# A change to a kernel

A Trainium2 kernel in Tile for eight cores. Each change is traced through the code before it is run; then its result is given, and at the end why.

## The inputs

From the reference program:

~~~python
kernel_name = 'mk_seq_preln_d1_jaxref_r8_2bed22'
~~~

The reference program's inputs, by name, type and shape, before any split over the cores:

~~~text
L0_attn_x: bfloat16 [2, 2048, 128]
L0_attn_in_proj_w: bfloat16 [128, 512]
L0_attn_conv_w: bfloat16 [256, 4]
L0_attn_conv_b: bfloat16 [256]
L0_attn_x_proj_w: bfloat16 [256, 40]
L0_attn_dt_proj_w: bfloat16 [8, 256]
L0_attn_dt_proj_b: bfloat16 [256]
L0_attn_A_log: bfloat16 [256, 16]
L0_attn_D: bfloat16 [256]
L0_attn_out_proj_w: bfloat16 [256, 128]
L0_attn_ln_g: bfloat16 [128]
L0_attn_ln_b: bfloat16 [128]
L0_ffn_centroids: bfloat16 [8, 128]
L0_ffn_gamma: bfloat16 [8, 128]
L0_ffn_beta: bfloat16 [8, 128]
L0_ffn_W1: bfloat16 [8, 512, 128]
L0_ffn_b1: bfloat16 [8, 512]
L0_ffn_W2: bfloat16 [8, 128, 512]
L0_ffn_b2: bfloat16 [8, 128]
~~~

## The kernel

This version passes the check below.

~~~python
from concourse import mybir
import concourse.bass as bass
F32 = mybir.dt.float32
BF = mybir.dt.bfloat16
U32 = mybir.dt.uint32
AF = mybir.ActivationFunctionType
OP = mybir.AluOpType
RG = [list(range(8))]
NCH = 4
TC = 512
TL = 64
PAD = 32
EPS = 1e-5
NEG = -1e30
def input_shard_spec():
    return {
        "L0_attn_dt_proj_w": (None, "core_b"),
        "L0_attn_dt_proj_b": ("core_b",),
        "L0_attn_A_log": ("core_b", "hbm"),
        "L0_attn_D": ("core_b",),
    }
def kernel(tc, ins, outs):
    nc = tc.nc
    V, S, G, PE, SY = nc.vector, nc.scalar, nc.gpsimd, nc.tensor, nc.sync
    I = {k[3:]: v[tuple(slice(None) for _ in v.shape)] for k, v in ins.items()}
    out = outs[0][:, :, :]
    from contextlib import ExitStack
    with ExitStack() as st:
        P = st.enter_context(tc.sbuf_pool(name="const", bufs=1))
        W = st.enter_context(tc.sbuf_pool(name="work", bufs=2))
        DR = st.enter_context(tc.tile_pool(name="dr", bufs=1, space=bass.MemoryType.DRAM))
        PJ = st.enter_context(tc.psum_pool(name="pj", bufs=2))
        YP = st.enter_context(tc.psum_pool(name="yp", bufs=1))
        TR = st.enter_context(tc.psum_pool(name="tr", bufs=1))
        HP = st.enter_context(tc.psum_pool(name="hp", bufs=3))
        MO = st.enter_context(tc.psum_pool(name="mo", bufs=1))
        pid = SY.partition_id()
        pida = S.partition_id()
        xt = P.tile([128, NCH, 128], BF, name="xt")
        xv = I["attn_x"].rearrange("b (c r t) d -> b r t c d", c=NCH, r=8)
        for b in range(2):
            SY.dma_start(out=xt[b * 64:(b + 1) * 64, :, :], in_=xv[b, bass.ds(pid, 1)].squeeze(0))
        bb = (pid >> 1) & 1
        bo = 1 - bb
        ab = (pida >> 1) & 1
        ao = 1 - ab
        ah = pida & 1
        wuz = P.tile([128, 3, 128], BF, name="wuz")
        ipw = I["attn_in_proj_w"].rearrange("c (z b d) -> c z b d", z=2, b=2)
        SY.dma_start(out=wuz[:, 0:2, :].unsqueeze(2), in_=ipw[:, :, bass.ds(bb, 1), :])
        SY.dma_start(out=wuz[:, 2:3, :], in_=ipw[:, 0, bass.ds(bo, 1), :])
        cwb = P.tile([128, 2, 512], BF, name="cwb")
        cwv = I["attn_conv_w"].rearrange("(b d) k -> b (d k)", b=2)
        SY.dma_start(out=cwb[:, 0, :], in_=cwv[bass.ds(bb, 1), :].broadcast_to((128, 512)))
        SY.dma_start(out=cwb[:, 1, :], in_=cwv[bass.ds(bo, 1), :].broadcast_to((128, 512)))
        rows = P.tile([32, 128], BF, name="rows")
        V.memset(rows[:], 0.0)
        cbv = I["attn_conv_b"].rearrange("(b d) -> b d", b=2)
        S.dma_start(out=rows[2:3, :], in_=cbv[bass.ds(ab, 1), :])
        S.dma_start(out=rows[3:4, :], in_=cbv[bass.ds(ao, 1), :])
        S.dma_start(out=rows[0:1, :], in_=I["attn_ln_g"].unsqueeze(0))
        S.dma_start(out=rows[1:2, :], in_=I["attn_ln_b"].unsqueeze(0))
        wx = P.tile([128, 2, 40], BF, name="wx")
        xpw = I["attn_x_proj_w"].rearrange("(b d) c -> b d c", b=2)
        S.dma_start(out=wx[:, 0:1, :], in_=xpw[bass.ds(ab, 1)].rearrange("b d c -> d b c"))
        S.dma_start(out=wx[:, 1:2, :], in_=xpw[bass.ds(ao, 1)].rearrange("b d c -> d b c"))
        SY.dma_start(out=rows[4:5, :], in_=I["attn_dt_proj_b"].unsqueeze(0))
        SY.dma_start(out=rows[5:6, :], in_=I["attn_D"].unsqueeze(0))
        SY.dma_start(out=rows[6:14, :], in_=I["ffn_gamma"][:, :])
        SY.dma_start(out=rows[14:22, :], in_=I["ffn_beta"][:, :])
        SY.dma_start(out=rows[22:30, :], in_=I["ffn_centroids"][:, :])
        alog = P.tile([128, 8], BF, name="alog")
        SY.dma_start(out=alog[:], in_=I["attn_A_log"][:, :])
        dtw = P.tile([16, 128], BF, name="dtw")
        SY.dma_start(out=dtw[0:8, :], in_=I["attn_dt_proj_w"][:, :])
        SY.dma_start(out=dtw[8:16, :], in_=I["attn_dt_proj_w"][:, :])
        wo = P.tile([128, 2, 128], BF, name="wo")
        SY.dma_start(out=wo[:], in_=I["attn_out_proj_w"].rearrange("(b d) m -> d b m", b=2))
        mb = P.tile([8, 8, 512], BF, name="mb")
        V.memset(mb[:], NEG)
        b2 = P.tile([8, 128], BF, name="b2")
        SY.dma_start(out=b2[:], in_=I["ffn_b2"][:, :])
        for e in range(8):
            SY.dma_start(out=mb[e:e + 1, e, :], in_=I["ffn_b1"][e:e + 1, :])
        w1r = P.tile([128, 32, 128], BF, name="w1r")
        SY.dma_start(out=w1r[:], in_=I["ffn_W1"].rearrange("e (k f) d -> f (e k) d", k=4))
        w2r = P.tile([128, 8, 512], BF, name="w2r")
        SY.dma_start(out=w2r[:], in_=I["ffn_W2"].rearrange("e d f -> d e f"))
        idf = P.tile([128, 128], F32, name="idf")
        idb = P.tile([128, 128], BF, name="idb")
        G.memset(idf[:], 1.0)
        G.affine_select(out=idf[:], in_=idf[:], compare_op=OP.is_equal, fill=0.0, base=0,
                        pattern=[[-1, 128]], channel_multiplier=1)
        V.tensor_copy(idb[:], idf[:])
        nh = P.tile([128, 8], F32, name="nh")
        G.memset(nh[:], -0.5)
        iot = P.tile([128, 8], F32, name="iot")
        iou = P.tile([128, 8], mybir.dt.int32, name="iou")
        G.iota(iou[:], pattern=[[1, 8]], base=0, channel_multiplier=0)
        V.tensor_copy(iot[:], iou[:])
        msk = P.tile([16, 1], F32, name="msk")
        G.memset(msk[:], -1.0)
        G.affine_select(out=msk[:], in_=msk[:], compare_op=OP.is_ge, fill=0.0, base=-8,
                        pattern=[[0, 1]], channel_multiplier=1)
        st6 = P.tile([128, NCH, 6], F32, name="st6")
        mv = P.tile([128, NCH, 2], F32, name="mv")
        for c in range(NCH):
            V.bn_stats(st6[:, c, :], xt[:, c, :])
        for c in range(NCH):
            V.bn_aggr(mv[:, c, :], st6[:, c, :])
        rs = P.tile([128, 2, NCH], F32, name="rs")
        V.tensor_scalar(rs[:, 0, :], mv[:, :, 1], 1.0 + EPS, EPS * EPS, OP.mult, OP.add)
        V.tensor_scalar(rs[:, 1, :], mv[:, :, 1], EPS, None, OP.add)
        rr = P.tile([128, 2, NCH], F32, name="rr")
        G.tensor_tensor(rr[:].rearrange("p a c -> p (a c)"), rs[:].rearrange("p a c -> p (a c)"), nh[:], OP.pow)
        xh = P.tile([128, NCH, 128], F32, name="xh")
        for c in range(NCH):
            V.tensor_scalar(xh[:, c, :], xt[:, c, :], mv[:, c, 0:1], rr[:, 0, c:c + 1], OP.subtract, OP.mult)
        pc = P.tile([128, 32], F32, name="pc")
        pps = TR.tile([128, 32], BF, name="pps", tag="tr")
        PE.transpose(pps[:], rows[:], idb[0:32, 0:32])
        V.tensor_copy(pc[:], pps[:])
        LNG, LNB, CB, DTB, DD = pc[:, 0:1], pc[:, 1:2], pc[:, 2:4], pc[:, 4:5], pc[:, 5:6]
        GAM, BET, CEN = pc[:, 6:14], pc[:, 14:22], pc[:, 22:30]
        wk = P.tile([128, 2, 4, 128], BF, name="wk")
        for s, src in ((0, 0), (1, 2)):
            V.tensor_tensor(wk[:, s, :, :], wuz[:, src, :].unsqueeze(1).broadcast_to((128, 4, 128)),
                            cwb[:, s, :].rearrange("p (d k) -> p k d", k=4), OP.mult)
        wxx = P.tile([128, 2, 32], BF, name="wxx")
        V.tensor_copy(wxx[:, :, 0:8], wx[:, :, 0:8])
        V.tensor_copy(wxx[:, :, 8:16], wx[:, :, 0:8])
        pidv = V.partition_id()
        vh = pidv & 1
        V.tensor_copy(wxx[:, :, 16:32].rearrange("p b (s n) -> p b s n", s=2),
                      wx[:, :, 8:40].rearrange("p b (s h n) -> p b s h n", s=2, h=2)[:, :, :, bass.ds(vh, 1), :].squeeze(3))
        am = P.tile([128, 8], F32, name="am")
        S.activation(am[:], alog[:], AF.Exp)
        V.tensor_scalar(am[:], am[:], -1.0, None, OP.mult)
        ddg = P.tile([128, 128], BF, name="ddg")
        dh = P.tile([128, 1], F32, name="dh")
        V.tensor_scalar(dh[:], DD, 0.5, None, OP.mult)
        V.tensor_scalar(ddg[:], idb[:], dh[:], None, OP.mult)
        xb = P.tile([128, PAD + NCH * TC], BF, name="xb")
        V.memset(xb[:, 0:PAD], 0.0)
        xs = P.tile([128, NCH, 2, 4, TL], BF, name="xs")
        with tc.collective(replica_groups=RG, shared_outs=[xb[:, PAD:]], sems=NCH) as cc:
            for c in range(NCH):
                tp = TR.tile([128, 128], F32, name="tp", tag="tr")
                PE.transpose(tp[:], xh[:, c, :], idf[:])
                V.tensor_scalar(xs[:, c], tp[:].rearrange("p (a t) -> p a t", a=2).unsqueeze(2).broadcast_to((128, 2, 4, TL)),
                                LNG, LNB, OP.mult, OP.add)
            for c in range(NCH):
                dst = xb[:, PAD + c * TC:PAD + (c + 1) * TC].rearrange("p (r t) -> p r t", r=8)
                inc = cc.remote_dma_broadcast_einops(dst, xs[:, c].rearrange("p a x t -> p (a x) t"), remote_sem=cc.sems[c],
                                                     rearrange="R p S f -> S p R f")
                cc.wait_inc(cc.sems[c], inc, acquire=[xb[:, PAD + c * TC:PAD + (c + 1) * TC]])
        xv1 = P.tile([128, NCH, 128], F32, name="xv1")
        for c in range(NCH):
            V.tensor_scalar(xv1[:, c, :], xt[:, c, :], mv[:, c, 0:1], rr[:, 1, c:c + 1], OP.subtract, OP.mult)
            G.tensor_tensor(xv1[:, c, :], xv1[:, c, :], xt[:, c, :], OP.add)
        uo = P.tile([128, NCH, TC], BF, name="uo")
        ux = P.tile([128, NCH, TC], BF, name="ux")
        zs = P.tile([128, NCH, TC], F32, name="zs")
        for c in range(NCH):
            for s, dst in ((0, uo), (1, ux)):
                ps = PJ.tile([128, TC], F32, name="ps", tag="pj")
                for k in range(4):
                    o = PAD + c * TC - 3 + k
                    PE.matmul(ps[:], wk[:, s, k, :], xb[:, o:o + TC], start=(k == 0), stop=(k == 3))
                S.activation(dst[:, c, :], ps[:], AF.Silu, bias=CB[:, s:s + 1])
        for c in range(NCH):
            ps = PJ.tile([128, TC], F32, name="ps", tag="pj")
            PE.matmul(ps[:], wuz[:, 1, :], xb[:, PAD + c * TC:PAD + (c + 1) * TC], start=True, stop=True)
            S.activation(zs[:, c, :], ps[:], AF.Silu)
        dbc = P.tile([32, NCH, TC], BF, name="dbc")
        dtk = P.tile([16, NCH, TC], BF, name="dtk")
        bc = []
        de = P.tile([128, NCH, TC], F32, name="de")
        du = P.tile([128, NCH, TC], BF, name="du")
        for c in range(NCH):
            ps = PJ.tile([32, TC], F32, name="psx", tag="pj")
            PE.matmul(ps[:], wxx[:, 0, :], uo[:, c, :], start=True, stop=False)
            PE.matmul(ps[:], wxx[:, 1, :], ux[:, c, :], start=False, stop=True)
            V.tensor_copy(dbc[:, c, :], ps[:])
            V.scalar_tensor_tensor(dtk[:, c, :], dbc[0:16, c, :], msk[:], ps[0:16, :], OP.mult, OP.add)
            bc.append(W.tile([128, 16, TC], BF, name="bc"))
            scr = DR.tile([16, TC], BF, name=f"scr{c}")
            SY.dma_start(out=scr[:], in_=dbc[16:32, c, :])
            for s in range(2):
                SY.dma_start(out=bc[c][:, s * 8:s * 8 + 8, :], in_=scr[s * 8:s * 8 + 8, :].unsqueeze(0).broadcast_to((128, 8, TC)))
            ps2 = PJ.tile([128, TC], F32, name="psd", tag="pj")
            PE.matmul(ps2[:], dtw[:], dtk[:, c, :], start=True, stop=True)
            S.activation(de[:, c, :], ps2[:], AF.Softplus, bias=DTB)
            V.tensor_tensor(du[:, c, :], de[:, c, :], uo[:, c, :], OP.mult)
        w1t = P.tile([128, 8, 512], BF, name="w1t")
        w2t = P.tile([128, 32, 128], BF, name="w2t")
        for e in range(8):
            t1 = TR.tile([128, 512], BF, name="t1", tag="tr")
            for k in range(4):
                PE.transpose(t1[:, k * 128:(k + 1) * 128], w1r[:, e * 4 + k, :], idb[:])
            nc.any.tensor_copy(w1t[:, e, :], t1[:])
            t2 = TR.tile([128, 512], BF, name="t2", tag="tr")
            for k in range(4):
                PE.transpose(t2[:, k * 128:(k + 1) * 128], w2r[:, e, k * 128:(k + 1) * 128], idb[:])
            nc.any.tensor_copy(w2t[:, e * 4:e * 4 + 4, :].rearrange("p k d -> p (k d)"), t2[:])
        ys = P.tile([128, NCH, 8, TL], BF, name="ys")
        yr = P.tile([128, NCH, 8, TL], BF, name="yr")
        fs_ = P.tile([128, NCH, 128], BF, name="fs_")
        fin = P.tile([128, NCH, 8, 128], BF, name="fin")
        ov = out.rearrange("b (c r t) d -> c b t r d", c=NCH, r=8)
        with tc.collective(replica_groups=RG, shared_outs=[yr[:], fin[:]], sems=2 * NCH) as cc:
            hprev = None
            for c in range(NCH):
                yp = YP.tile([128, TC], F32, name="yp")
                PE.matmul(yp[:], ddg[:], uo[:, c, :], start=True, stop=False)
                hcur = []
                for n in range(8):
                    da = W.tile([128, TC], F32, name="da", bufs=6)
                    db = W.tile([128, TC], BF, name="db", bufs=6)
                    h = W.tile([128, TC], BF, name="h", bufs=12)
                    q = W.tile([128, TC], BF, name="q", bufs=4)
                    S.activation(da[:], de[:, c, :], AF.Exp, scale=am[:, n:n + 1])
                    V.tensor_tensor(db[:], du[:, c, :], bc[c][:, n, :], OP.mult)
                    init = 0.0 if c == 0 else hprev[n][:, TC - 1:TC]
                    V.tensor_tensor_scan(h[:], da[:], db[:], init, OP.mult, OP.add)
                    G.tensor_tensor(q[:], h[:], bc[c][:, 8 + n, :], OP.mult)
                    PE.matmul(yp[:], idb[:], q[:], start=False, stop=(n == 7))
                    hcur.append(h)
                hprev = hcur
                V.tensor_tensor(ys[:, c].rearrange("p s t -> p (s t)"), yp[:], zs[:, c, :], OP.mult)
                inc = cc.remote_dma_broadcast_einops(yr[:, c], ys[:, c], remote_sem=cc.sems[c], rearrange="R p S f -> S p R f")
                cc.wait_inc(cc.sems[c], inc, acquire=[yr[:, c]])
                po = MO.tile([128, 128], F32, name="po", tag="mo")
                for a in range(2):
                    for k in range(4):
                        PE.matmul(po[a * 64:(a + 1) * 64, :], yr[:, c, 4 * a + k, :], wo[:, k // 2, :], start=(k == 0), stop=(k == 3))
                x1 = W.tile([128, 128], F32, name="x1")
                V.tensor_tensor(x1[:], po[:], xv1[:, c, :], OP.add)
                s6 = W.tile([128, 6], F32, name="s6")
                m2 = W.tile([128, 2], F32, name="m2")
                V.bn_stats(s6[:], x1[:])
                V.bn_aggr(m2[:], s6[:])
                r2 = W.tile([128, 2], F32, name="r2")
                V.tensor_scalar(r2[:, 0:1], m2[:, 1:2], 1.0 + EPS, EPS * EPS, OP.mult, OP.add)
                V.tensor_scalar(r2[:, 1:2], m2[:, 1:2], EPS, None, OP.add)
                r3 = W.tile([128, 2], F32, name="r3")
                G.tensor_tensor(r3[:], r2[:], nh[:, 0:2], OP.pow)
                f = W.tile([128, 128], F32, name="f")
                V.tensor_scalar(f[:], x1[:], m2[:, 0:1], r3[:, 1:2], OP.subtract, OP.mult)
                fb = W.tile([128, 128], BF, name="fb")
                V.tensor_scalar(fb[:], x1[:], m2[:, 0:1], r3[:, 0:1], OP.subtract, OP.mult)
                V.tensor_tensor(x1[:], x1[:], f[:], OP.add)
                tp = TR.tile([128, 128], F32, name="tpf", tag="tr")
                PE.transpose(tp[:], f[:], idf[:])
                fT = W.tile([128, 128], F32, name="fT")
                V.tensor_copy(fT[:], tp[:])
                sc = TR.tile([128, 8], F32, name="sc", tag="tr")
                PE.matmul(sc[:], fT[:], CEN, start=True, stop=True)
                scs = W.tile([128, 8], F32, name="scs")
                V.tensor_copy(scs[:], sc[:])
                mx = W.tile([128, 8], F32, name="mx")
                V.max(mx[:], scs[:])
                ix = W.tile([128, 8], U32, name="ix")
                V.max_index(ix[:], mx[:], scs[:])
                ixf = W.tile([128, 1], F32, name="ixf")
                V.tensor_copy(ixf[:], ix[:, 0:1])
                oh = W.tile([128, 8], BF, name="oh")
                V.tensor_scalar(oh[:], iot[:], ixf[:], None, OP.is_equal)
                al = W.tile([128, 1], F32, name="al")
                S.activation(al[:], mx[:, 0:1], AF.Exp, scale=-1.0)
                V.tensor_scalar(al[:], al[:], 1.0, None, OP.add)
                V.reciprocal(al[:], al[:])
                ohp = TR.tile([8, 128], BF, name="ohp", tag="tr")
                PE.transpose(ohp[:], oh[:], idb[:])
                ohT = W.tile([8, 128], BF, name="ohT")
                V.tensor_copy(ohT[:], ohp[:])
                fbp = TR.tile([128, 128], BF, name="fbp", tag="tr")
                PE.transpose(fbp[:], fb[:], idb[:])
                fbT = W.tile([128, 128], BF, name="fbT")
                V.tensor_copy(fbT[:], fbp[:])
                hd = W.tile([128, 32, 128], BF, name="hd")
                mo = MO.tile([128, 128], F32, name="mop", tag="mo")
                PE.matmul(mo[:], ohT[:], b2[:], start=True, stop=False)
                for e in range(8):
                    he = W.tile([128, 128], BF, name="he")
                    V.tensor_scalar(he[:], fbT[:], GAM[:, e:e + 1], BET[:, e:e + 1], OP.mult, OP.add)
                    hp = HP.tile([128, 4, 128], F32, name="hp")
                    for k in range(4):
                        PE.matmul(hp[:, k, :], w1t[:, e, k * 128:(k + 1) * 128], he[:], start=True, stop=False)
                        PE.matmul(hp[:, k, :], mb[:, e, k * 128:(k + 1) * 128], ohT[:], start=False, stop=True)
                    S.activation(hd[:, e * 4:e * 4 + 4, :], hp[:], AF.Relu)
                for j in range(32):
                    PE.matmul(mo[:], hd[:, j, :], w2t[:, j, :], start=False, stop=(j == 31))
                V.scalar_tensor_tensor(fs_[:, c, :], mo[:], al[:], x1[:], OP.mult, OP.add)
                inc = cc.remote_dma_broadcast_einops(fin[:, c], fs_[:, c], remote_sem=cc.sems[NCH + c], repeat="R p f -> S p R f")
                cc.wait_inc(cc.sems[NCH + c], inc, acquire=[fin[:, c]])
                for b in range(2):
                    SY.dma_start(out=ov[c, b], in_=fin[b * 64:(b + 1) * 64, c])
~~~

## The check

Each version is built for the chip and then run in the instruction-level simulator with its race detector on. The run must end, and the outputs must be finite and agree with the reference within bounds. A version can fail by a data race, a semaphore race, a deadlock, NaN or inf, wrong values, a read of memory that it has not written, or a refusal by the build. The simulator fills memory that was never written with NaN and refuses most reads of bytes that still belong to an earlier tile. Tile gives a tile its slot at its first write; tiles of one tag take their slots in the order in which the code first writes them, while other ready work may be reordered; a deadlock over slots is found when the kernel is built.

## Change 1, to the kernel above

~~~diff
--- before.py
+++ after.py
@@ -12,6 +12,7 @@
 PAD = 32
 EPS = 1e-5
 NEG = -1e30
+LOOK = 4
 def input_shard_spec():
     return {
         "L0_attn_dt_proj_w": (None, "core_b"),
@@ -29,22 +30,51 @@
         P = st.enter_context(tc.sbuf_pool(name="const", bufs=1))
         W = st.enter_context(tc.sbuf_pool(name="work", bufs=2))
         DR = st.enter_context(tc.tile_pool(name="dr", bufs=1, space=bass.MemoryType.DRAM))
-        PJ = st.enter_context(tc.psum_pool(name="pj", bufs=2))
+        PJ = st.enter_context(tc.psum_pool(name="pj", bufs=3))
         YP = st.enter_context(tc.psum_pool(name="yp", bufs=1))
         TR = st.enter_context(tc.psum_pool(name="tr", bufs=1))
-        HP = st.enter_context(tc.psum_pool(name="hp", bufs=3))
+        HP = st.enter_context(tc.psum_pool(name="hp", bufs=2))
         MO = st.enter_context(tc.psum_pool(name="mo", bufs=1))
+        xb = P.tile([128, PAD + NCH * TC], BF, name="xb")
+        wt = P.tile([128, 8, 1024], BF, name="wt")
+        ys = P.tile([128, NCH, 8, TL], BF, name="ys")
+        yr = P.tile([128, NCH, 8, TL], BF, name="yr")
+        fs_ = P.tile([128, NCH, 128], BF, name="fs_")
+        fin = P.tile([128, NCH, 8, 128], BF, name="fin")
+        st.enter_context(tc.manual_schedule())
+        cc = st.enter_context(tc.collective(replica_groups=RG, shared_outs=[xb[:, PAD:], wt[:], yr[:], fin[:]], sems=3 * NCH + 1))
+        SX, SW, SYR, SF = cc.sems[0:NCH], cc.sems[NCH], cc.sems[NCH + 1:2 * NCH + 1], cc.sems[2 * NCH + 1:3 * NCH + 1]
+        idf = P.tile([128, 128], F32, name="idf")
+        G.memset(idf[:], 1.0)
+        G.affine_select(out=idf[:], in_=idf[:], compare_op=OP.is_equal, fill=0.0, base=0,
+                        pattern=[[-1, 128]], channel_multiplier=1)
+        nh = P.tile([128, 8], F32, name="nh")
+        G.memset(nh[:], -0.5)
+        iot = P.tile([128, 8], F32, name="iot")
+        iou = P.tile([128, 8], mybir.dt.int32, name="iou")
+        G.iota(iou[:], pattern=[[1, 8]], base=0, channel_multiplier=0)
+        msk = P.tile([16, 1], F32, name="msk")
+        G.memset(msk[:], -1.0)
+        G.affine_select(out=msk[:], in_=msk[:], compare_op=OP.is_ge, fill=0.0, base=-8,
+                        pattern=[[0, 1]], channel_multiplier=1)
         pid = SY.partition_id()
         pida = S.partition_id()
         xt = P.tile([128, NCH, 128], BF, name="xt")
         xv = I["attn_x"].rearrange("b (c r t) d -> b r t c d", c=NCH, r=8)
-        for b in range(2):
-            SY.dma_start(out=xt[b * 64:(b + 1) * 64, :, :], in_=xv[b, bass.ds(pid, 1)].squeeze(0))
+        SY.dma_start(out=xt[0:64, :, :], in_=xv[0, bass.ds(pid, 1)].squeeze(0))
+        S.dma_start(out=xt[64:128, :, :], in_=xv[1, bass.ds(pida, 1)].squeeze(0))
         bb = (pid >> 1) & 1
         bo = 1 - bb
         ab = (pida >> 1) & 1
         ao = 1 - ab
-        ah = pida & 1
+        rowa = P.tile([4, 128], BF, name="rowa")
+        rows = P.tile([32, 128], BF, name="rows")
+        V.memset(rows[:], 0.0)
+        cbv = I["attn_conv_b"].rearrange("(b d) -> b d", b=2)
+        S.dma_start(out=rowa[0:1, :], in_=I["attn_ln_g"].unsqueeze(0))
+        S.dma_start(out=rowa[1:2, :], in_=I["attn_ln_b"].unsqueeze(0))
+        S.dma_start(out=rowa[2:3, :], in_=cbv[bass.ds(ab, 1), :])
+        S.dma_start(out=rowa[3:4, :], in_=cbv[bass.ds(ao, 1), :])
         wuz = P.tile([128, 3, 128], BF, name="wuz")
         ipw = I["attn_in_proj_w"].rearrange("c (z b d) -> c z b d", z=2, b=2)
         SY.dma_start(out=wuz[:, 0:2, :].unsqueeze(2), in_=ipw[:, :, bass.ds(bb, 1), :])
@@ -53,55 +83,40 @@
         cwv = I["attn_conv_w"].rearrange("(b d) k -> b (d k)", b=2)
         SY.dma_start(out=cwb[:, 0, :], in_=cwv[bass.ds(bb, 1), :].broadcast_to((128, 512)))
         SY.dma_start(out=cwb[:, 1, :], in_=cwv[bass.ds(bo, 1), :].broadcast_to((128, 512)))
-        rows = P.tile([32, 128], BF, name="rows")
-        V.memset(rows[:], 0.0)
-        cbv = I["attn_conv_b"].rearrange("(b d) -> b d", b=2)
-        S.dma_start(out=rows[2:3, :], in_=cbv[bass.ds(ab, 1), :])
-        S.dma_start(out=rows[3:4, :], in_=cbv[bass.ds(ao, 1), :])
-        S.dma_start(out=rows[0:1, :], in_=I["attn_ln_g"].unsqueeze(0))
-        S.dma_start(out=rows[1:2, :], in_=I["attn_ln_b"].unsqueeze(0))
         wx = P.tile([128, 2, 40], BF, name="wx")
         xpw = I["attn_x_proj_w"].rearrange("(b d) c -> b d c", b=2)
-        S.dma_start(out=wx[:, 0:1, :], in_=xpw[bass.ds(ab, 1)].rearrange("b d c -> d b c"))
-        S.dma_start(out=wx[:, 1:2, :], in_=xpw[bass.ds(ao, 1)].rearrange("b d c -> d b c"))
+        SY.dma_start(out=wx[:, 0:1, :], in_=xpw[bass.ds(bb, 1)].rearrange("b d c -> d b c"))
+        SY.dma_start(out=wx[:, 1:2, :], in_=xpw[bass.ds(bo, 1)].rearrange("b d c -> d b c"))
+        alog = P.tile([128, 8], BF, name="alog")
+        S.dma_start(out=alog[:], in_=I["attn_A_log"][:, :])
         SY.dma_start(out=rows[4:5, :], in_=I["attn_dt_proj_b"].unsqueeze(0))
         SY.dma_start(out=rows[5:6, :], in_=I["attn_D"].unsqueeze(0))
+        dtw = P.tile([16, 128], BF, name="dtw")
+        SY.dma_start(out=dtw[0:8, :], in_=I["attn_dt_proj_w"][:, :])
+        SY.dma_start(out=dtw[8:16, :], in_=I["attn_dt_proj_w"][:, :])
         SY.dma_start(out=rows[6:14, :], in_=I["ffn_gamma"][:, :])
         SY.dma_start(out=rows[14:22, :], in_=I["ffn_beta"][:, :])
         SY.dma_start(out=rows[22:30, :], in_=I["ffn_centroids"][:, :])
-        alog = P.tile([128, 8], BF, name="alog")
-        SY.dma_start(out=alog[:], in_=I["attn_A_log"][:, :])
-        dtw = P.tile([16, 128], BF, name="dtw")
-        SY.dma_start(out=dtw[0:8, :], in_=I["attn_dt_proj_w"][:, :])
-        SY.dma_start(out=dtw[8:16, :], in_=I["attn_dt_proj_w"][:, :])
+        w1r = P.tile([128, 4, 128], BF, name="w1r")
+        SY.dma_start(out=w1r[:], in_=I["ffn_W1"][bass.ds(pid, 1)].squeeze(0).rearrange("(k f) d -> f k d", k=4))
+        w2r = P.tile([128, 512], BF, name="w2r")
+        SY.dma_start(out=w2r[:], in_=I["ffn_W2"][bass.ds(pid, 1)].squeeze(0))
         wo = P.tile([128, 2, 128], BF, name="wo")
         SY.dma_start(out=wo[:], in_=I["attn_out_proj_w"].rearrange("(b d) m -> d b m", b=2))
-        mb = P.tile([8, 8, 512], BF, name="mb")
-        V.memset(mb[:], NEG)
-        b2 = P.tile([8, 128], BF, name="b2")
-        SY.dma_start(out=b2[:], in_=I["ffn_b2"][:, :])
-        for e in range(8):
-            SY.dma_start(out=mb[e:e + 1, e, :], in_=I["ffn_b1"][e:e + 1, :])
-        w1r = P.tile([128, 32, 128], BF, name="w1r")
-        SY.dma_start(out=w1r[:], in_=I["ffn_W1"].rearrange("e (k f) d -> f (e k) d", k=4))
-        w2r = P.tile([128, 8, 512], BF, name="w2r")
-        SY.dma_start(out=w2r[:], in_=I["ffn_W2"].rearrange("e d f -> d e f"))
-        idf = P.tile([128, 128], F32, name="idf")
+        b2 = P.tile([128, 128], BF, name="b2")
+        V.memset(b2[:], 0.0)
+        SY.dma_start(out=b2[0:8, :], in_=I["ffn_b2"][:, :])
+        b1t = P.tile([8, 512], BF, name="b1t")
+        SY.dma_start(out=b1t[:], in_=I["ffn_b1"][:, :])
         idb = P.tile([128, 128], BF, name="idb")
-        G.memset(idf[:], 1.0)
-        G.affine_select(out=idf[:], in_=idf[:], compare_op=OP.is_equal, fill=0.0, base=0,
-                        pattern=[[-1, 128]], channel_multiplier=1)
+        wrm = P.tile([128, 512], BF, name="wrm")
+        V.memset(wrm[:], 0.0)
         V.tensor_copy(idb[:], idf[:])
-        nh = P.tile([128, 8], F32, name="nh")
-        G.memset(nh[:], -0.5)
-        iot = P.tile([128, 8], F32, name="iot")
-        iou = P.tile([128, 8], mybir.dt.int32, name="iou")
-        G.iota(iou[:], pattern=[[1, 8]], base=0, channel_multiplier=0)
-        V.tensor_copy(iot[:], iou[:])
-        msk = P.tile([16, 1], F32, name="msk")
-        G.memset(msk[:], -1.0)
-        G.affine_select(out=msk[:], in_=msk[:], compare_op=OP.is_ge, fill=0.0, base=-8,
-                        pattern=[[0, 1]], channel_multiplier=1)
+        def warm(k):
+            for _ in range(k):
+                w = PJ.tile([128, 512], F32, name="wps", tag="pj")
+                PE.matmul(w[:], wrm[:, 0:128], wrm[:], start=True, stop=True)
+        warm(8)
         st6 = P.tile([128, NCH, 6], F32, name="st6")
         mv = P.tile([128, NCH, 2], F32, name="mv")
         for c in range(NCH):
@@ -111,17 +126,34 @@
         rs = P.tile([128, 2, NCH], F32, name="rs")
         V.tensor_scalar(rs[:, 0, :], mv[:, :, 1], 1.0 + EPS, EPS * EPS, OP.mult, OP.add)
         V.tensor_scalar(rs[:, 1, :], mv[:, :, 1], EPS, None, OP.add)
+        rq = P.tile([128, 2, NCH], F32, name="rq")
+        S.activation(rq[:], rs[:], AF.Sqrt)
         rr = P.tile([128, 2, NCH], F32, name="rr")
-        G.tensor_tensor(rr[:].rearrange("p a c -> p (a c)"), rs[:].rearrange("p a c -> p (a c)"), nh[:], OP.pow)
+        V.reciprocal(rr[:], rq[:])
         xh = P.tile([128, NCH, 128], F32, name="xh")
+        pa = P.tile([128, 4], F32, name="pa")
+        pps0 = TR.tile([128, 4], BF, name="pps0", tag="tr")
+        PE.transpose(pps0[:], rowa[:], idb[0:4, 0:4])
+        V.tensor_copy(pa[:], pps0[:])
+        LNG, LNB, CB = pa[:, 0:1], pa[:, 1:2], pa[:, 2:4]
+        xs = P.tile([128, NCH, 2, 4, TL], BF, name="xs")
         for c in range(NCH):
             V.tensor_scalar(xh[:, c, :], xt[:, c, :], mv[:, c, 0:1], rr[:, 0, c:c + 1], OP.subtract, OP.mult)
-        pc = P.tile([128, 32], F32, name="pc")
-        pps = TR.tile([128, 32], BF, name="pps", tag="tr")
-        PE.transpose(pps[:], rows[:], idb[0:32, 0:32])
-        V.tensor_copy(pc[:], pps[:])
-        LNG, LNB, CB, DTB, DD = pc[:, 0:1], pc[:, 1:2], pc[:, 2:4], pc[:, 4:5], pc[:, 5:6]
-        GAM, BET, CEN = pc[:, 6:14], pc[:, 14:22], pc[:, 22:30]
+        for c in range(NCH):
+            tp = PJ.tile([128, 128], F32, name="tp", tag="pj")
+            PE.transpose(tp[:], xh[:, c, :], idf[:])
+            src = tp[:].rearrange("p (a t) -> p a t", a=2).unsqueeze(2).broadcast_to((128, 2, 4, TL))
+            if c % 2 == 0:
+                V.tensor_scalar(xs[:, c], src, LNG, LNB, OP.mult, OP.add)
+            else:
+                S.activation(xs[:, c], src, AF.Identity, scale=LNG, bias=LNB)
+            dst = xb[:, PAD + c * TC:PAD + (c + 1) * TC].rearrange("p (r t) -> p r t", r=8)
+            inc = cc.remote_dma_broadcast_einops(dst, xs[:, c].rearrange("p a x t -> p (a x) t"), remote_sem=SX[c],
+                                                 rearrange="R p S f -> S p R f")
+            cc.wait_inc(SX[c], inc, acquire=[xb[:, PAD + c * TC:PAD + (c + 1) * TC]])
+        V.memset(xb[:, 0:PAD], 0.0)
+        am = P.tile([128, 8], F32, name="am")
+        S.activation(am[:], alog[:], AF.Exp)
         wk = P.tile([128, 2, 4, 128], BF, name="wk")
         for s, src in ((0, 0), (1, 2)):
             V.tensor_tensor(wk[:, s, :, :], wuz[:, src, :].unsqueeze(1).broadcast_to((128, 4, 128)),
@@ -133,166 +165,266 @@
         vh = pidv & 1
         V.tensor_copy(wxx[:, :, 16:32].rearrange("p b (s n) -> p b s n", s=2),
                       wx[:, :, 8:40].rearrange("p b (s h n) -> p b s h n", s=2, h=2)[:, :, :, bass.ds(vh, 1), :].squeeze(3))
-        am = P.tile([128, 8], F32, name="am")
-        S.activation(am[:], alog[:], AF.Exp)
         V.tensor_scalar(am[:], am[:], -1.0, None, OP.mult)
+        pc = P.tile([128, 32], F32, name="pc")
+        pps = TR.tile([128, 32], BF, name="pps", tag="tr")
+        PE.transpose(pps[:], rows[:], idb[0:32, 0:32])
+        V.tensor_copy(pc[:], pps[:])
+        DTB, DD = pc[:, 4:5], pc[:, 5:6]
+        GAM, BET, CEN = pc[:, 6:14], pc[:, 14:22], pc[:, 22:30]
         ddg = P.tile([128, 128], BF, name="ddg")
         dh = P.tile([128, 1], F32, name="dh")
         V.tensor_scalar(dh[:], DD, 0.5, None, OP.mult)
         V.tensor_scalar(ddg[:], idb[:], dh[:], None, OP.mult)
-        xb = P.tile([128, PAD + NCH * TC], BF, name="xb")
-        V.memset(xb[:, 0:PAD], 0.0)
-        xs = P.tile([128, NCH, 2, 4, TL], BF, name="xs")
-        with tc.collective(replica_groups=RG, shared_outs=[xb[:, PAD:]], sems=NCH) as cc:
-            for c in range(NCH):
-                tp = TR.tile([128, 128], F32, name="tp", tag="tr")
-                PE.transpose(tp[:], xh[:, c, :], idf[:])
-                V.tensor_scalar(xs[:, c], tp[:].rearrange("p (a t) -> p a t", a=2).unsqueeze(2).broadcast_to((128, 2, 4, TL)),
-                                LNG, LNB, OP.mult, OP.add)
-            for c in range(NCH):
-                dst = xb[:, PAD + c * TC:PAD + (c + 1) * TC].rearrange("p (r t) -> p r t", r=8)
-                inc = cc.remote_dma_broadcast_einops(dst, xs[:, c].rearrange("p a x t -> p (a x) t"), remote_sem=cc.sems[c],
-                                                     rearrange="R p S f -> S p R f")
-                cc.wait_inc(cc.sems[c], inc, acquire=[xb[:, PAD + c * TC:PAD + (c + 1) * TC]])
-        xv1 = P.tile([128, NCH, 128], F32, name="xv1")
-        for c in range(NCH):
-            V.tensor_scalar(xv1[:, c, :], xt[:, c, :], mv[:, c, 0:1], rr[:, 1, c:c + 1], OP.subtract, OP.mult)
-            G.tensor_tensor(xv1[:, c, :], xv1[:, c, :], xt[:, c, :], OP.add)
+        sel = P.tile([32, 8, 128], BF, name="sel")
+        V.tensor_copy(sel[:], idb[0:32, 16:24].unsqueeze(2).broadcast_to((32, 8, 128)))
+        V.tensor_copy(iot[:], iou[:])
+        nid = P.tile([8, 8], F32, name="nid")
+        V.tensor_scalar(nid[:], idf[0:8, 0:8], 1.0, -NEG, OP.subtract, OP.mult)
+        mb = P.tile([128, 8, 512], BF, name="mb")
+        G.memset(mb[:], 0.0)
+        ohT = [P.tile([128, 128], BF, name=f"ohT{k}") for k in range(2)]
+        for t in ohT:
+            G.memset(t[:], 0.0)
+        for e in range(8):
+            G.tensor_scalar(mb[0:8, e, :], b1t[:], idf[0:8, e:e + 1], nid[:, e:e + 1], OP.mult, OP.add)
         uo = P.tile([128, NCH, TC], BF, name="uo")
         ux = P.tile([128, NCH, TC], BF, name="ux")
         zs = P.tile([128, NCH, TC], F32, name="zs")
-        for c in range(NCH):
-            for s, dst in ((0, uo), (1, ux)):
-                ps = PJ.tile([128, TC], F32, name="ps", tag="pj")
-                for k in range(4):
-                    o = PAD + c * TC - 3 + k
-                    PE.matmul(ps[:], wk[:, s, k, :], xb[:, o:o + TC], start=(k == 0), stop=(k == 3))
-                S.activation(dst[:, c, :], ps[:], AF.Silu, bias=CB[:, s:s + 1])
-        for c in range(NCH):
+        dbc = P.tile([32, NCH, TC], BF, name="dbc")
+        dtk = P.tile([16, NCH, TC], BF, name="dtk")
+        de = P.tile([128, NCH, TC], F32, name="de")
+        du = P.tile([128, NCH, TC], BF, name="du")
+        xv1 = P.tile([128, NCH, 128], F32, name="xv1")
+        def conv(c, s):
+            dst = (uo, ux)[s]
+            ps = PJ.tile([128, TC], F32, name="ps", tag="pj")
+            for k in range(4):
+                o = PAD + c * TC - 3 + k
+                PE.matmul(ps[:], wk[:, s, k, :], xb[:, o:o + TC], start=(k == 0), stop=(k == 3))
+            S.activation(dst[:, c, :], ps[:], AF.Silu, bias=CB[:, s:s + 1])
+        def zproj(c):
             ps = PJ.tile([128, TC], F32, name="ps", tag="pj")
             PE.matmul(ps[:], wuz[:, 1, :], xb[:, PAD + c * TC:PAD + (c + 1) * TC], start=True, stop=True)
             S.activation(zs[:, c, :], ps[:], AF.Silu)
-        dbc = P.tile([32, NCH, TC], BF, name="dbc")
-        dtk = P.tile([16, NCH, TC], BF, name="dtk")
-        bc = []
-        de = P.tile([128, NCH, TC], F32, name="de")
-        du = P.tile([128, NCH, TC], BF, name="du")
-        for c in range(NCH):
+        dps = {}
+        def xproj(c):
             ps = PJ.tile([32, TC], F32, name="psx", tag="pj")
             PE.matmul(ps[:], wxx[:, 0, :], uo[:, c, :], start=True, stop=False)
             PE.matmul(ps[:], wxx[:, 1, :], ux[:, c, :], start=False, stop=True)
-            V.tensor_copy(dbc[:, c, :], ps[:])
+            if c == 0:
+                V.tensor_copy(dbc[:, c, :], ps[:])
+            else:
+                S.activation(dbc[:, c, :], ps[:], AF.Copy)
             V.scalar_tensor_tensor(dtk[:, c, :], dbc[0:16, c, :], msk[:], ps[0:16, :], OP.mult, OP.add)
-            bc.append(W.tile([128, 16, TC], BF, name="bc"))
-            scr = DR.tile([16, TC], BF, name=f"scr{c}")
-            SY.dma_start(out=scr[:], in_=dbc[16:32, c, :])
-            for s in range(2):
-                SY.dma_start(out=bc[c][:, s * 8:s * 8 + 8, :], in_=scr[s * 8:s * 8 + 8, :].unsqueeze(0).broadcast_to((128, 8, TC)))
             ps2 = PJ.tile([128, TC], F32, name="psd", tag="pj")
             PE.matmul(ps2[:], dtw[:], dtk[:, c, :], start=True, stop=True)
-            S.activation(de[:, c, :], ps2[:], AF.Softplus, bias=DTB)
-            V.tensor_tensor(du[:, c, :], de[:, c, :], uo[:, c, :], OP.mult)
-        w1t = P.tile([128, 8, 512], BF, name="w1t")
-        w2t = P.tile([128, 32, 128], BF, name="w2t")
-        for e in range(8):
-            t1 = TR.tile([128, 512], BF, name="t1", tag="tr")
-            for k in range(4):
-                PE.transpose(t1[:, k * 128:(k + 1) * 128], w1r[:, e * 4 + k, :], idb[:])
-            nc.any.tensor_copy(w1t[:, e, :], t1[:])
-            t2 = TR.tile([128, 512], BF, name="t2", tag="tr")
-            for k in range(4):
-                PE.transpose(t2[:, k * 128:(k + 1) * 128], w2r[:, e, k * 128:(k + 1) * 128], idb[:])
-            nc.any.tensor_copy(w2t[:, e * 4:e * 4 + 4, :].rearrange("p k d -> p (k d)"), t2[:])
-        ys = P.tile([128, NCH, 8, TL], BF, name="ys")
-        yr = P.tile([128, NCH, 8, TL], BF, name="yr")
-        fs_ = P.tile([128, NCH, 128], BF, name="fs_")
-        fin = P.tile([128, NCH, 8, 128], BF, name="fin")
+            dps[c] = ps2
+        def softplus(c):
+            S.activation(de[:, c, :], dps[c][:], AF.Softplus, bias=DTB)
+            (V if c == 0 else G).tensor_tensor(du[:, c, :], de[:, c, :], uo[:, c, :], OP.mult)
+        bc = {}
+        scr = {}
+        def bstore(c):
+            scr[c] = DR.tile([16, TC], BF, name=f"scr{c}")
+            SY.dma_start(out=scr[c][:], in_=dbc[16:32, c, :])
+        def bload(c):
+            bc[c] = W.tile([128, 16, TC], BF, name="bc")
+            for s in ((8, 12), (4, 8), (12, 16)) if c == 0 else ((0, 4), (8, 12), (4, 8), (12, 16)):
+                SY.dma_start(out=bc[c][:, s[0]:s[1], :],
+                             in_=scr[c][s[0]:s[1], :].unsqueeze(0).broadcast_to((128, s[1] - s[0], TC)))
+        das, hh, yps = {}, {}, {}
+        def expo(c, n):
+            da = W.tile([128, TC], F32, name="da", bufs=8)
+            S.activation(da[:], de[:, c, :], AF.Exp, scale=am[:, n:n + 1])
+            das[c, n] = da
+        def scan(c, n):
+            if n == 0:
+                yps[c] = YP.tile([128, TC], F32, name="yp")
+                PE.matmul(yps[c][:], ddg[:], uo[:, c, :], start=True, stop=False)
+            db = W.tile([128, TC], BF, name="db", bufs=4)
+            h = W.tile([128, TC], BF, name="h", bufs=12)
+            q = W.tile([128, TC], BF, name="q", bufs=4)
+            if c == 0 and n < 4:
+                bp = HP.tile([128, TC], F32, name="bp", tag="hp")
+                PE.matmul(bp[:], sel[:, n, :], dbc[:, 0, :], start=True, stop=True)
+                V.tensor_tensor(db[:], du[:, c, :], bp[:], OP.mult)
+            else:
+                V.tensor_tensor(db[:], du[:, c, :], bc[c][:, n, :], OP.mult)
+            init = 0.0 if c == 0 else hh[c - 1, n][:, TC - 1:TC]
+            V.tensor_tensor_scan(h[:], das[c, n][:], db[:], init, OP.mult, OP.add)
+            hh[c, n] = h
+            G.tensor_tensor(q[:], h[:], bc[c][:, 8 + n, :], OP.mult)
+            return q
+        def acc(c, n, q):
+            PE.matmul(yps[c][:], idb[:], q[:], start=False, stop=(n == 7))
+        def yout(c):
+            V.tensor_tensor(ys[:, c].rearrange("p s t -> p (s t)"), yps[c][:], zs[:, c, :], OP.mult)
+            inc = cc.remote_dma_broadcast_einops(yr[:, c], ys[:, c], remote_sem=SYR[c], rearrange="R p S f -> S p R f")
+            cc.wait_inc(SYR[c], inc, acquire=[yr[:, c]])
+        m = {}
+        def m1(c):
+            po = TR.tile([128, 128], F32, name="po", tag="tr")
+            for a in range(2):
+                for k in range(4):
+                    PE.matmul(po[a * 64:(a + 1) * 64, :], yr[:, c, 4 * a + k, :], wo[:, k // 2, :], start=(k == 0), stop=(k == 3))
+            x1 = W.tile([128, 128], F32, name="x1")
+            V.tensor_tensor(x1[:], po[:], xv1[:, c, :], OP.add)
+            s6 = W.tile([128, 6], F32, name="s6")
+            m2 = W.tile([128, 2], F32, name="m2")
+            V.bn_stats(s6[:], x1[:])
+            V.bn_aggr(m2[:], s6[:])
+            r2 = W.tile([128, 2], F32, name="r2")
+            V.tensor_scalar(r2[:, 0:1], m2[:, 1:2], 1.0 + EPS, EPS * EPS, OP.mult, OP.add)
+            V.tensor_scalar(r2[:, 1:2], m2[:, 1:2], EPS, None, OP.add)
+            r3 = W.tile([128, 2], F32, name="r3")
+            G.tensor_tensor(r3[:], r2[:], nh[:, 0:2], OP.pow)
+            m[c] = dict(x1=x1, m2=m2, r3=r3)
+        def m2f(c):
+            d = m[c]
+            x1, m2, r3 = d["x1"], d["m2"], d["r3"]
+            f = W.tile([128, 128], F32, name="f")
+            V.tensor_scalar(f[:], x1[:], m2[:, 0:1], r3[:, 1:2], OP.subtract, OP.mult)
+            fb = W.tile([128, 128], BF, name="fb")
+            V.tensor_scalar(fb[:], x1[:], m2[:, 0:1], r3[:, 0:1], OP.subtract, OP.mult)
+            V.tensor_tensor(x1[:], x1[:], f[:], OP.add)
+            tp = TR.tile([128, 128], F32, name="tpf", tag="tr")
+            PE.transpose(tp[:], f[:], idf[:])
+            fT = W.tile([128, 128], F32, name="fT")
+            S.activation(fT[:], tp[:], AF.Copy)
+            fbp = TR.tile([128, 128], BF, name="fbp", tag="tr")
+            PE.transpose(fbp[:], fb[:], idb[:])
+            d["fbT"] = W.tile([128, 128], BF, name="fbT")
+            S.activation(d["fbT"][:], fbp[:], AF.Copy)
+            d["sc"] = TR.tile([128, 8], F32, name="sc", tag="tr")
+            PE.matmul(d["sc"][:], fT[:], CEN, start=True, stop=True)
+        def m3(c):
+            d = m[c]
+            scs = W.tile([128, 8], F32, name="scs")
+            V.tensor_copy(scs[:], d["sc"][:])
+            mx = W.tile([128, 8], F32, name="mx")
+            V.max(mx[:], scs[:])
+            ix = W.tile([128, 8], U32, name="ix")
+            V.max_index(ix[:], mx[:], scs[:])
+            ixf = W.tile([128, 1], F32, name="ixf")
+            V.tensor_copy(ixf[:], ix[:, 0:1])
+            oh = W.tile([128, 8], BF, name="oh")
+            V.tensor_scalar(oh[:], iot[:], ixf[:], None, OP.is_equal)
+            al = W.tile([128, 1], F32, name="al")
+            S.activation(al[:], mx[:, 0:1], AF.Exp, scale=-1.0)
+            ohp = TR.tile([8, 128], BF, name="ohp", tag="tr")
+            PE.transpose(ohp[:], oh[:], idb[:])
+            S.activation(ohT[c % 2][0:8, :], ohp[:], AF.Copy)
+            d["al"] = al
+        def m4(c):
+            d = m[c]
+            V.tensor_scalar(d["al"][:], d["al"][:], 1.0, None, OP.add)
+            V.reciprocal(d["al"][:], d["al"][:])
+            d["he"] = W.tile([128, 8, 128], BF, name="he")
+            for e in range(8):
+                V.tensor_scalar(d["he"][:, e, :], d["fbT"][:], GAM[:, e:e + 1], BET[:, e:e + 1], OP.mult, OP.add)
+            d["hd"] = W.tile([128, 32, 128], BF, name="hd")
+        def m5(c, e):
+            d = m[c]
+            if e < 8:
+                hp = HP.tile([128, 4, 128], F32, name="hp", tag="hp")
+                for k in range(4):
+                    PE.matmul(hp[:, k, :], wt[:, e, k * 128:(k + 1) * 128], d["he"][:, e, :], start=True, stop=False)
+                    PE.matmul(hp[:, k, :], mb[:, e, k * 128:(k + 1) * 128], ohT[c % 2][:], start=False, stop=True)
+                S.activation(d["hd"][:, e * 4:e * 4 + 4, :], hp[:], AF.Relu)
+            if e == 0:
+                d["mo"] = MO.tile([128, 128], F32, name="mop")
+                PE.matmul(d["mo"][:], ohT[c % 2][:], b2[:], start=True, stop=False)
+            else:
+                for j in range(4 * (e - 1), 4 * e):
+                    PE.matmul(d["mo"][:], d["hd"][:, j, :], wt[:, e - 1, 512 + (j % 4) * 128:512 + (j % 4 + 1) * 128],
+                              start=False, stop=(j == 31))
         ov = out.rearrange("b (c r t) d -> c b t r d", c=NCH, r=8)
-        with tc.collective(replica_groups=RG, shared_outs=[yr[:], fin[:]], sems=2 * NCH) as cc:
-            hprev = None
-            for c in range(NCH):
-                yp = YP.tile([128, TC], F32, name="yp")
-                PE.matmul(yp[:], ddg[:], uo[:, c, :], start=True, stop=False)
-                hcur = []
-                for n in range(8):
-                    da = W.tile([128, TC], F32, name="da", bufs=6)
-                    db = W.tile([128, TC], BF, name="db", bufs=6)
-                    h = W.tile([128, TC], BF, name="h", bufs=12)
-                    q = W.tile([128, TC], BF, name="q", bufs=4)
-                    S.activation(da[:], de[:, c, :], AF.Exp, scale=am[:, n:n + 1])
-                    V.tensor_tensor(db[:], du[:, c, :], bc[c][:, n, :], OP.mult)
-                    init = 0.0 if c == 0 else hprev[n][:, TC - 1:TC]
-                    V.tensor_tensor_scan(h[:], da[:], db[:], init, OP.mult, OP.add)
-                    G.tensor_tensor(q[:], h[:], bc[c][:, 8 + n, :], OP.mult)
-                    PE.matmul(yp[:], idb[:], q[:], start=False, stop=(n == 7))
-                    hcur.append(h)
-                hprev = hcur
-                V.tensor_tensor(ys[:, c].rearrange("p s t -> p (s t)"), yp[:], zs[:, c, :], OP.mult)
-                inc = cc.remote_dma_broadcast_einops(yr[:, c], ys[:, c], remote_sem=cc.sems[c], rearrange="R p S f -> S p R f")
-                cc.wait_inc(cc.sems[c], inc, acquire=[yr[:, c]])
-                po = MO.tile([128, 128], F32, name="po", tag="mo")
-                for a in range(2):
-                    for k in range(4):
-                        PE.matmul(po[a * 64:(a + 1) * 64, :], yr[:, c, 4 * a + k, :], wo[:, k // 2, :], start=(k == 0), stop=(k == 3))
-                x1 = W.tile([128, 128], F32, name="x1")
-                V.tensor_tensor(x1[:], po[:], xv1[:, c, :], OP.add)
-                s6 = W.tile([128, 6], F32, name="s6")
-                m2 = W.tile([128, 2], F32, name="m2")
-                V.bn_stats(s6[:], x1[:])
-                V.bn_aggr(m2[:], s6[:])
-                r2 = W.tile([128, 2], F32, name="r2")
-                V.tensor_scalar(r2[:, 0:1], m2[:, 1:2], 1.0 + EPS, EPS * EPS, OP.mult, OP.add)
-                V.tensor_scalar(r2[:, 1:2], m2[:, 1:2], EPS, None, OP.add)
-                r3 = W.tile([128, 2], F32, name="r3")
-                G.tensor_tensor(r3[:], r2[:], nh[:, 0:2], OP.pow)
-                f = W.tile([128, 128], F32, name="f")
-                V.tensor_scalar(f[:], x1[:], m2[:, 0:1], r3[:, 1:2], OP.subtract, OP.mult)
-                fb = W.tile([128, 128], BF, name="fb")
-                V.tensor_scalar(fb[:], x1[:], m2[:, 0:1], r3[:, 0:1], OP.subtract, OP.mult)
-                V.tensor_tensor(x1[:], x1[:], f[:], OP.add)
-                tp = TR.tile([128, 128], F32, name="tpf", tag="tr")
-                PE.transpose(tp[:], f[:], idf[:])
-                fT = W.tile([128, 128], F32, name="fT")
-                V.tensor_copy(fT[:], tp[:])
-                sc = TR.tile([128, 8], F32, name="sc", tag="tr")
-                PE.matmul(sc[:], fT[:], CEN, start=True, stop=True)
-                scs = W.tile([128, 8], F32, name="scs")
-                V.tensor_copy(scs[:], sc[:])
-                mx = W.tile([128, 8], F32, name="mx")
-                V.max(mx[:], scs[:])
-                ix = W.tile([128, 8], U32, name="ix")
-                V.max_index(ix[:], mx[:], scs[:])
-                ixf = W.tile([128, 1], F32, name="ixf")
-                V.tensor_copy(ixf[:], ix[:, 0:1])
-                oh = W.tile([128, 8], BF, name="oh")
-                V.tensor_scalar(oh[:], iot[:], ixf[:], None, OP.is_equal)
-                al = W.tile([128, 1], F32, name="al")
-                S.activation(al[:], mx[:, 0:1], AF.Exp, scale=-1.0)
-                V.tensor_scalar(al[:], al[:], 1.0, None, OP.add)
-                V.reciprocal(al[:], al[:])
-                ohp = TR.tile([8, 128], BF, name="ohp", tag="tr")
-                PE.transpose(ohp[:], oh[:], idb[:])
-                ohT = W.tile([8, 128], BF, name="ohT")
-                V.tensor_copy(ohT[:], ohp[:])
-                fbp = TR.tile([128, 128], BF, name="fbp", tag="tr")
-                PE.transpose(fbp[:], fb[:], idb[:])
-                fbT = W.tile([128, 128], BF, name="fbT")
-                V.tensor_copy(fbT[:], fbp[:])
-                hd = W.tile([128, 32, 128], BF, name="hd")
-                mo = MO.tile([128, 128], F32, name="mop", tag="mo")
-                PE.matmul(mo[:], ohT[:], b2[:], start=True, stop=False)
-                for e in range(8):
-                    he = W.tile([128, 128], BF, name="he")
-                    V.tensor_scalar(he[:], fbT[:], GAM[:, e:e + 1], BET[:, e:e + 1], OP.mult, OP.add)
-                    hp = HP.tile([128, 4, 128], F32, name="hp")
-                    for k in range(4):
-                        PE.matmul(hp[:, k, :], w1t[:, e, k * 128:(k + 1) * 128], he[:], start=True, stop=False)
-                        PE.matmul(hp[:, k, :], mb[:, e, k * 128:(k + 1) * 128], ohT[:], start=False, stop=True)
-                    S.activation(hd[:, e * 4:e * 4 + 4, :], hp[:], AF.Relu)
-                for j in range(32):
-                    PE.matmul(mo[:], hd[:, j, :], w2t[:, j, :], start=False, stop=(j == 31))
-                V.scalar_tensor_tensor(fs_[:, c, :], mo[:], al[:], x1[:], OP.mult, OP.add)
-                inc = cc.remote_dma_broadcast_einops(fin[:, c], fs_[:, c], remote_sem=cc.sems[NCH + c], repeat="R p f -> S p R f")
-                cc.wait_inc(cc.sems[NCH + c], inc, acquire=[fin[:, c]])
-                for b in range(2):
-                    SY.dma_start(out=ov[c, b], in_=fin[b * 64:(b + 1) * 64, c])
+        def m6(c):
+            d = m[c]
+            V.scalar_tensor_tensor(fs_[:, c, :], d["mo"][:], d["al"][:], d["x1"][:], OP.mult, OP.add)
+            inc = cc.remote_dma_broadcast_einops(fin[:, c], fs_[:, c], remote_sem=SF[c], repeat="R p f -> S p R f")
+            cc.wait_inc(SF[c], inc, acquire=[fin[:, c]])
+            for b in range(2):
+                (SY, S)[b if c == NCH - 1 else 0].dma_start(out=ov[c, b], in_=fin[b * 64:(b + 1) * 64, c])
+        def weights():
+            wn = P.tile([128, 1024], BF, name="wn")
+            for j, src in ((0, [w1r[:, k, :] for k in range(4)]), (1, [w2r[:, k * 128:(k + 1) * 128] for k in range(4)])):
+                t1 = TR.tile([128, 512], BF, name="t1", tag="tr")
+                for k in range(4):
+                    PE.transpose(t1[:, k * 128:(k + 1) * 128], src[k], idb[:])
+                S.activation(wn[:, j * 512:(j + 1) * 512], t1[:], AF.Copy)
+            inc = cc.remote_dma_broadcast_einops(wt[:], wn[:], remote_sem=SW, repeat="R p f -> S p R f")
+            cc.wait_inc(SW, inc, acquire=[wt[:]])
+        def xres(c):
+            V.tensor_scalar(xv1[:, c, :], xt[:, c, :], mv[:, c, 0:1], rr[:, 1, c:c + 1], OP.subtract, OP.mult)
+            G.tensor_tensor(xv1[:, c, :], xv1[:, c, :], xt[:, c, :], OP.add)
+        warm(4)
+        conv(0, 0)
+        conv(0, 1)
+        zproj(0)
+        xproj(0)
+        bstore(0)
+        bload(0)
+        conv(1, 0)
+        softplus(0)
+        for n in range(8):
+            expo(0, n)
+        weights()
+        pend = None
+        block = [lambda: conv(1, 1), lambda: zproj(1), lambda: (xproj(1), conv(2, 0)), lambda: (conv(2, 1), zproj(2)),
+                 lambda: (xproj(2), conv(3, 0)), lambda: (conv(3, 1), zproj(3)), lambda: xproj(3), lambda: None]
+        for c in range(NCH):
+            for n in range(8):
+                q = scan(c, n)
+                if c == 0:
+                    block[n]()
+                    if n < 4:
+                        xres(n)
+                    if n == 7:
+                        for k in range(1, NCH):
+                            softplus(k)
+                            bstore(k)
+                        bload(1)
+                        for k in range(LOOK):
+                            expo(1, k)
+                else:
+                    i = c * 8 + n + LOOK
+                    if i < NCH * 8:
+                        expo(i // 8, i % 8)
+                if c > 1:
+                    p = c - 2
+                    if n < 4:
+                        m5(p, 4 + n)
+                    elif n == 4:
+                        m5(p, 8)
+                        m6(p)
+                if c > 0:
+                    p = c - 1
+                    if n == 1:
+                        m1(p)
+                    elif n == 2:
+                        m2f(p)
+                    elif n == 3:
+                        m3(p)
+                    elif n == 4:
+                        m4(p)
+                        m5(p, 0)
+                    elif n >= 5:
+                        m5(p, n - 4)
+                acc(c, n, q)
+            yout(c)
+            if 1 <= c + 2 < NCH:
+                bload(c + 2)
+        p = NCH - 2
+        for e in range(4, 9):
+            m5(p, e)
+        m6(p)
+        p = NCH - 1
+        m1(p)
+        m2f(p)
+        m3(p)
+        m4(p)
+        for e in range(9):
+            m5(p, e)
+        m6(p)
~~~

### Trace

1. The hunks, in order.
 - `LOOK = 4`.
 - PSUM: `pj` 2 to 3, `hp` 3 to 2. The shared buffers move to the top.
 - `tc.manual_schedule()` and one collective with 13 semaphores span the rest.
 - The `xt` load is split over two queues. `rowa` [4,128] holds the first four constant rows.
 - `w1r`/`w2r` shrink to one expert per core. `b2` is padded to 128 rows; `b1t` and the `wrm` warm-up matmuls are new.
 - The first rstd uses Sqrt and reciprocal. The x transposes move to tag `pj`, and odd chunks go through ScalarE.
 - `sel`, `nid`, padded `mb` and two fixed `ohT` are new.
 - Projection, scan and MoE become functions interleaved by hand. `po` moves to tag `tr`. Expert weights are broadcast into `wt` [128,8,1024].

2. PSUM banks: 3+1+1+2+1 = 8. `bp` [128,512] F32 is 2 KiB, and `hp` [128,4,128] F32 is 2 KiB, so tag `hp` stays at one bank per slot. `t1` in BF16 is 1 KiB. All fit.

3. Semaphores: `SX` is 0..3, `SW` is 4, `SYR` is 5..8, `SF` is 9..12, which makes 13 = 3*4+1. Each gets one broadcast and one wait. No later broadcast can fill an earlier wait. Each destination slice is also used once, so no remote write meets an old reader.

4. Does tag `pj` with three slots deadlock? `dps[c] = ps2` is read only in `softplus(c)`, and for c = 1..3 that comes at n == 7.
 - n=2: `xproj(1)` takes psx and psd1; psx is freed and psd1 is held. `conv(2,0)` follows on a free slot.
 - n=3: `conv(2,1)`, `zproj(2)`. Each tile is freed by its Silu.
 - n=4: `xproj(2)` holds psd1 + psx2, then psd1 + psd2 = 2 slots. After its two readers psx2 is free, and `conv(3,0)` takes it.
 - n=5: `conv(3,1)` and `zproj(3)` go through that one slot in turn.
 - n=6: psx3 takes it. The `psd` matmul reads `dtk`, which `V.scalar_tensor_tensor(dtk...)` writes after reading psx3. Both readers of psx3 therefore precede psd3, and psd3 takes the slot.
 Three are held and nothing asks for a fourth before `softplus(1)`. With slots taken from a free pool the count is exactly enough. Strict rotation would instead make `zproj(2)` wait for `softplus(1)` behind itself. Allocation is described as being from a free pool, so this closes, with no spare slot.

5. Tag `tr`, one slot: does `sc`, held from `m2f` (n=2) to `m3` (n=3), meet another `tr` tile? Between them come `acc(c,2)`, `scan(c,3)`, an `expo` and, for c > 1, an `m5`, using `hp` and `mop`. `m3` first does `V.tensor_copy(scs[:], d["sc"][:])` and then writes `ohp`. `weights()` is finished before the loop. Closed.

6. `mop`, one slot: `m5(0,0)` is at c=1,n=4 and `m5(0,8); m6(0)` at c=2,n=4. In that iteration the `c > 1` branch stands above the `c > 0` branch, so `m6(0)` precedes `m5(1,0)`. The tail finishes e=4..8 and `m6(2)` before p=3. `yp` is read by `yout(c)` before `scan(c+1,0)`. Closed.

7. Work tiles.
 - `da`, 8 slots: `expo(0,0..7)` fills all. `expo(1,0..3)` is emitted after scans 0..7. Later, i = 8c+n+4 keeps at most about 5 live, and the last i=31 is at c=3,n=3.
 - `h`, 12 slots: at `scan(c,n)` the tile twelve back is h(c-1,n-4) for n>=4, already used as init by `scan(c,n-4)`. For n<4 it belongs to chunk c-2.
 - `bc`, 2 slots: `bload(2)` after chunk 0 takes the slot of bc[0], whose readers are all emitted. `bload(3)` follows chunk 1.
 - `x1`: for p = 0 and 1, x1(p) is read in `m6(p)` at n=4, after x1(p+1) is allocated at n=1. Two slots hold both.
 - `hd`, `he`, `fbT`, `al` have at most two live chunks.

8. Is unwritten `bc[0]` read? `bload(0)` loads rows 4:8, 8:12 and 12:16, not 0:4. For `c == 0 and n < 4`, `scan` takes `bp`; C rows 8+n are all loaded. `sel` comes from `idb[0:32, 16:24]`, so `sel[:, n, :]` is one at partition 16+n across 128 columns. The matmul gives `dbc[16+n]` on every partition, equal to `scr[n]`. All 32 partitions of `dbc[:,0]` are written. The multiply has one PSUM operand, which is legal.

9. `mb`: `nid` = (idf-1)*1e30, so 0 on the diagonal and -1e30 elsewhere. Row p of `mb[:, e]` is b1 for p=e and -1e30 otherwise, as before. Rows 8..127 of `mb`, `ohT` and `b2` are zero, so K=128 adds nothing. `ohT[c%2]`: `m3(2)` writes index 0 at c=3,n=3, after `m5(0,8)` at c=2,n=4. `m3(3)` follows `m5(1,8)`.

10. PSUM bits. In `hp` each k group runs start then stop before the next k starts, so clearing the bank's bits costs nothing; the Trainium skill's PSUM page says that only bits are cleared. `mo` is alone in its bank with one start at e=0, and `m5(c,e)` accumulates experts e-1 for j = 4(e-1)..4e-1. At e=8 j reaches 31 and stops. `bp` is one group. `yp` has its own bank.

11. Weights: core r transposes expert r. `wt[:, e, k*128...]` is W1^T and `wt[:, e-1, 512 + (j%4)*128...]` is W2 block j%4, matching `w2t[:, j]`. The repeat form is the one used for `fin`. Each transpose has an even run.

12. Constants: `pa` gives LNG, LNB and CB from rows 0..3 of `rowa`, all four loaded. `rows` is zeroed and then rows 4..29 are loaded, so the K=32 transpose reads no garbage. `xb[:, 0:PAD]` is zeroed before `conv(0,0)`. `iot` is copied before `m3`, and `xv1` is filled by `xres(0..3)` in chunk 0 before `m1(0)`. Sqrt plus reciprocal replaces pow; the Trainium skill's ScalarE page measures sqrt at 58 ULP at worst on [1,2), far below BF16 rounding.

13. Engine legality: GpSimd touches only SBUF in `mb`, `du`, `q` and `xres`. BF16 reads of PSUM by ScalarE are legal. No DMA touches PSUM. The `wps` tiles read the zeroed `wrm` and are never read themselves.

14. SBUF per partition: constants are about 110 KB (`wt` 16384, `mb`, `zs`, `de`, `fin` 8192 each, and the rest). Work: bc 32768 + da 16384 + hd 16384 + h 12288 + db, q, he 4096 each + small about 5 KB = about 95 KB. That is about 205,000 bytes against about 208 KiB, roughly 8 KB clear.

15. Cross-core waits: all cores run the same order, and each broadcast precedes its own wait and depends only on earlier work. No cycle appears. Which engine carries `wait_inc` is not printed.

16. Weighing: no certain fault is met. The riskiest place is `psd3` in tag `pj`, closed by the read of psx3 in `V.scalar_tensor_tensor(dtk...)` before the `psd` matmul. What remains is slot policy under manual order. The forecast is a pass, with a slot deadlock as the main alternative.

Verdict before the run: it passes the check (chance of passing: 77 in 100).

### Result

The version passed the check.

## Why change 1 passed

A near version deadlocked:

~~~text
concourse.bass_interp.DeadlockException: Deadlock detected!
Tile mop_912 (needed by I-913, InstMatmult from kernel.py::337) is waiting for a slot of tag 'mop' (without tag= or offset=, a tile's tag is its name) of pool 'mo' (bufs=1); all of that tag's slots are held by mop_658.
If the tiles on a line above must be live at the same time, raise bufs= for their tag or give some of them another tag.
Core 0, ins I-914, InstMatmult from kernel.py::340 deadlocked waiting for instruction I-913, InstMatmult from kernel.py::337 to start in instruction I-914
[cut]
~~~

From that version to this one:

~~~diff
--- before.py
+++ after.py
@@ -393,4 +393,11 @@
                     if i < NCH * 8:
                         expo(i // 8, i % 8)
+                if c > 1:
+                    p = c - 2
+                    if n < 4:
+                        m5(p, 4 + n)
+                    elif n == 4:
+                        m5(p, 8)
+                        m6(p)
                 if c > 0:
                     p = c - 1
@@ -406,11 +413,4 @@
                     elif n >= 5:
                         m5(p, n - 4)
-                if c > 1:
-                    p = c - 2
-                    if n < 4:
-                        m5(p, 4 + n)
-                    elif n == 4:
-                        m5(p, 8)
-                        m6(p)
                 acc(c, n, q)
             yout(c)
~~~

The place most easily broken is pool `mo`, one slot for tag `mop`. Chunk p's accumulator is first written in `m5(p, 0)` and last read by `V.scalar_tensor_tensor(fs_...)` in `m6(p)`, for p = 0 and 1 one chunk of scans later. At c=2, n=4 both meet: `m5(0, 8)` and `m6(0)` finish chunk 0, and `m5(1, 0)` opens chunk 1. Here the `if c > 1:` block stands above `if c > 0:`, so the slot is free before `mop` is needed again. The same holds at c=3, n=4. After the loop `m6(2)` precedes `m5(3, 0)`.

The near version had the blocks the other way. `m5(1, 0)` asked for `mop_912` at I-913 while `mop_658`, likely chunk 0's, was held. I-914, likely the first matmul of `m5(0, 8)`, stood behind it, and the release needs `m6(0)`, which reads the result of `m5(0, 8)`. That is a cycle.

The deciding rule comes from the message: a tile waits while all slots of its tag are held. The code, under `tc.manual_schedule()`, supplies the order. The earlier kernel completed each chunk's `mop` before the next began.

On a chip. No chip run of this version is shown, and a pass in the simulator leaves that open.

The trace in hindsight. The forecast was right. Step 6 decided it: it places `m5(0,8); m6(0)` and `m5(1,0)` at c=2, n=4 and closes on the block order, exactly the lines that differ in the near version. 

Step 16 ranked `psd3` in tag `pj` as riskiest, though the near run broke at `mop`. Step 4 rested on free-pool slot choice under manual order. The pass settles that three `pj` slots suffice; strict rotation was not run. Step 15 left open which engine carries `wait_inc`: by default it executes nothing, and later accesses of the acquired buffers wait.

To carry over. When chunks are interleaved by hand in a manual schedule, check for each one-slot tag that the old tile's last reader is written above the new tile's first write in the iteration where both occur.
